# A change to a kernel

A Trainium2 kernel in raw Bass. Each change is traced through the code before it is run; then its result is given, and at the end why.

## The inputs

From the reference program:

~~~python
kernel_name = 'mk_gnn_preln_d2_gnn_r8_c543f5'
~~~

The reference program's inputs, by name, type and shape:

~~~text
x: float32 [12500, 128]
src: int32 [400000]
dst: int32 [400000]
edge_weight: float32 [400000]
L0_gnn_W1_w: float32 [128, 128]
L0_gnn_W1_b: float32 [128]
L1_gnn_W_self0: float32 [128, 128]
L1_gnn_W_neigh0: float32 [128, 128]
L1_gnn_b0: float32 [128]
L1_gnn_W_self1: float32 [128, 128]
L1_gnn_W_neigh1: float32 [128, 128]
L1_gnn_b1: float32 [128]
~~~

## The kernel

This version passes the check below. Parts that the changes do not touch are left out, as marked.

~~~python
from contextlib import ExitStack
import math
import numpy as np
import concourse.bass as bass
from concourse import mybir
P = 128
CHUNKS = 5
SUBS = 5
GROUP = P * CHUNKS
STEP = GROUP * SUBS
SLOTS = CHUNKS * SUBS
WIDE = 250
HALF = 7
ROW0 = 132
PARTS = 3
W0 = PARTS * P + 4
W1C = PARTS * P
EPS = 1e-5
SLOPE = 0.01
BANK = 512
STEPS = (50, 54, 57)
GROUPS = STEPS[0]
HEAD = GROUPS * P
TAIL_EDGE = 283264
RSUBS = 5
HOTS = 3
DEEP = 5
LAGS = 11
SIGMA = 5.0
TAIL_SIGMA = 4.0
MOST = 2
CENTRE = 98
VISITS_AT_ONCE = {1: 8, 2: 6}
AT_ONCE = 4
CHECKED_TO = 12
SOONER = (0, 3, 0)
BUILD_BANKS = (0, 1, 5)
LATE_BANKS = (4, 5)
FIRST_DUE = 150
EMPTY = 9
LATE = 2
ALU = mybir.AluOpType
ACT = mybir.ActivationFunctionType
AX = mybir.AxisListType
# ... lines 45 to 49 left out
def visits_of(a, n, n_nodes, n_edges, sigma=SIGMA):
    e = n_edges * (math.sqrt(min(a + n, n_nodes) / n_nodes) - math.sqrt(a / n_nodes))
    return math.ceil((e + sigma * math.sqrt(e)) / P)
def plan_batches(n_nodes, n_edges):
# ... lines 54 to 66 left out
    for n in reversed(ns):
        vs = [visits_of(a, n, n_nodes, n_edges)]
        for count in ((8, 28, 32, 60) if a == 0 else (P // 2, P // 2) if vs[0] * P > 384 else (P,)):
            batches.append((a, n, [visits_of(a + i * n, n, n_nodes, n_edges) for i in range(count)]))
            a += count * n
    for first, last in zip(STEPS, STEPS[1:]):
        for g in range(first, last, 2):
            batches.append((g * P, 2, [visits_of(g * P + i * 2, 2, n_nodes, n_edges) for i in range(P if g + 1 < last else P // 2)]))
    return batches
def plan_units(batches):
    units = []
    for k, (a, n, vs) in enumerate(batches):
        i = 0
        while i < len(vs):
            m = 1
            while i + m < len(vs) and (m + 1) * n <= AT_ONCE and (a + i * n) // P == (a + (i + m + 1) * n - 1) // P:
                m += 1
            units.append((k, i, m))
            i += m
    return units
def plan_hots(batches):
    hots = []
    for k, (a, n, vs) in enumerate(batches):
        b, most, deep = 0, VISITS_AT_ONCE[n], max(vs)
        while b < len(vs):
            v, m = vs[b], 1
            if v >= most:
                for j in range(0, v, most):
                    hots.append((k, b, 1, j, min(most, v - j)))
            else:
                while b + m < len(vs) and vs[b + m] == v and (v in (1, deep)) and (m + 1) * v <= most:
                    m += 1
                hots.append((k, b, m, 0, v))
            b += m
    return hots
def thirds(n, k):
    return (n + 2 - k) // 3
def program(nc, x, src, dst, W1, b1, Ws0, Wn0, c0, Ws1, Wn1, c1, out, n_nodes):
# ... lines 105 to 134 left out
    assert all(len(unit_groups[q]) == 1 and unit_groups[q][0] < CHECKED_TO for q in checked)
    visits_in = [sum(unit_visits[q] for q in units_of[g]) for g in range(STEPS[2])]
    starts_at = [int(a) for a in np.cumsum([0] + visits_in)]
    hots = plan_hots(batches)
    hots_to = [int(a) for a in np.cumsum([m * n for _, _, m, _, n in hots])]
# ... lines 140 to 143 left out
    assert all(batches[f[0]][1] == 2 for f in hots[hots_in[0]:])
    tails = tiles - GROUPS
    tail_visits = [visits_of((GROUPS + i) * P, P, n_nodes, n_edges, TAIL_SIGMA) for i in range(tails)]
    deepest_tail = max(tail_visits)
    subs = []
    for i, v in enumerate(tail_visits):
        m = -(-v // CHUNKS)
        at = [v * j // m for j in range(m + 1)]
        subs += [(i, a, b - a) for a, b in zip(at, at[1:])]
    subs_of = [[u for u, s in enumerate(subs) if s[0] == i] for i in range(tails)]
    n_subs = len(subs)
    tails_of = [tiles - n for n in STEPS]
    first_sub = [subs_of[STEPS[nth] - GROUPS][0] for nth in range(3)]
    steps_before = [sum(STEPS[:nth]) for nth in range(4)]
    tails_before = [sum(tails_of[:nth]) for nth in range(4)]
    subs_before = [sum(n_subs - f for f in first_sub[:nth]) for nth in range(4)]
    gathered_to, so_far = [], [0] * RSUBS
    for nth in range(3):
        for u in range(first_sub[nth], n_subs):
            m = subs_before[nth] + u - first_sub[nth]
            so_far[m % RSUBS] += subs[u][2]
            gathered_to.append(so_far[m % RSUBS])
    built_in = [{}, dict(zip((12, 23, 34, 45), range(STEPS[0], STEPS[1]))), dict(zip((14, 28, 42), range(STEPS[1], STEPS[2])))]
    due_at, tail_at, dense_at, order, rank_at, places = [], [], [], [], [], []
    for nth in range(3):
        steps = STEPS[nth]
        before_sub = [sum(n * max(1.0, 18 / tail_visits[i]) for i, _, n in subs[first_sub[nth]:u]) for u in range(n_subs)]
        due_at.append([int(FIRST_DUE + (steps * tiles - 8 - FIRST_DUE) * before_sub[u] / before_sub[-1]) for u in range(n_subs)])
        ends_at = {due_at[nth][subs_of[i][-1]] // tiles if nth else i + steps - tails_of[0]: i for i in range(steps - GROUPS, tails_of[0])}
        assert len(ends_at) == tails_of[nth] and min(ends_at) >= 2
        tail_at.append([ends_at.get(s) for s in range(steps)])
        if nth == 0:
            dense_at.append(list(range(steps)))
        else:
            kept = iter(dense_at[-1][:-3:-1] + dense_at[-1][:-2])
            dense_at.append([built_in[nth][s] if s in built_in[nth] else next(kept) for s in range(steps)])
        places.append(2 * steps + EMPTY)
        tile_at = [t for s in range(steps) for t in (dense_at[nth][s], None if tail_at[nth][s] is None else GROUPS + tail_at[nth][s])]
        tile_at[-2:-2] = [None] * EMPTY
        order.append([t for t in tile_at if t is not None])
        rank_at.append([None if t is None else order[nth].index(t) for t in tile_at])
    loads_to, stores_to, so_far = {}, {}, [[0, 0], [GROUPS // 2, GROUPS // 2]]
    for nth in range(1, 3):
        for s in range(2, STEPS[nth]):
            k = (s + nth) % 2
            if s in built_in[nth]:
                so_far[1][k] += nth == 1
                stores_to[built_in[nth][s]] = so_far[1][k]
            else:
                so_far[0][k] += 1
                loads_to[nth, s] = so_far[0][k]
    assert all(len(o) == tiles for o in order) and (n_edges - TAIL_EDGE) % P == 0
    table0 = nc.dram_tensor("table0", [rows, ROW0], F32).ap()
    table1 = nc.dram_tensor("table1", [rows, 2 * P], F32).ap()
    table2 = nc.dram_tensor("table2", [rows, 2 * P], F32).ap()
    hidden = nc.dram_tensor("hidden", [rows, P], F32).ap()
    parts0 = nc.dram_tensor("parts0", [rows, W0], BF16).ap()
    parts1 = nc.dram_tensor("parts1", [rows, W1C], BF16).ap()
    parts2 = nc.dram_tensor("parts2", [rows, W1C], BF16).ap()
    counts = nc.dram_tensor("counts", [STEPS[1], P, tiles * P], BF16).ap()
    records = nc.dram_tensor("records", [n_edges + pad, 2], F32).ap()
    ends_d = nc.dram_tensor("ends_d", [rows + 1], F32).ap()
    tail_d = [nc.dram_tensor(f"tail_d{k}", [n_edges - TAIL_EDGE + P * deepest_tail], I32).ap() for k in range(2)]
    tables = (table0, table1, table2)
    parts_of = (parts0, parts1, parts2)
    with ExitStack() as ctx:
        def sb(name, shape, dt=F32):
            return ctx.enter_context(nc.sbuf_tensor(name, shape, dt))
        def sem(name):
            return ctx.enter_context(nc.semaphore(name))
        C_COLS = tiles * P // 2
        XP_COLS = tiles * W0 // 2
        A_X = 2 * C_COLS
        A_RING = A_X + XP_COLS
        A_L = A_RING + RSUBS * CHUNKS * W0 // 2
        L_COLS = 4436
        A_K = A_L + L_COLS
        HOT_LOW = max(VISITS_AT_ONCE.values()) * P // 2
        HOT_COLS = HOT_LOW + max(n * m for n, m in VISITS_AT_ONCE.items()) * tiles // 2
        TAIL_COLS = tails * deepest_tail
        K_COLS = 4 * key_cols + keys // 2 + P // 2 + HOTS * HOT_COLS + P + 1280 + 2 * TAIL_COLS + RSUBS * CHUNKS * P // 2
        arena_cols = A_K + K_COLS
        arena = sb("arena", [P, arena_cols])
        def view(at, *shape, dt=F32, p=P):
            n = int(np.prod(shape))
            a = arena[0:p, at:at + (n if dt in (F32, I32) else (n + 1) // 2)]
            if dt != F32:
                a = a.bitcast(dt)[:, 0:n]
            names = "abcd"[:len(shape)]
            return a.rearrange(f"p ({' '.join(names)}) -> p {' '.join(names)}", **dict(zip(names, shape)))
# ... lines 234 to 263 left out
        S = view(at, RSUBS * CHUNKS, P, dt=BF16)
# ... lines 265 to 273 left out
        A_HOT = at
# ... lines 275 to 279 left out
        A_LAND = at
# ... lines 281 to 287 left out
        X = view(0, tiles, P)
# ... lines 289 to 302 left out
        def part(*shape, dt=F32, p=P):
            a = view(place[0], *shape, dt=dt, p=p)
            n = int(np.prod(shape))
            place[0] += n if dt in (F32, I32) else (n + 1) // 2
            return a
# ... lines 308 to 328 left out
        SPLIT_AT = 9 * HALF
# ... lines 330 to 343 left out
        ps = ctx.enter_context(nc.psum_tensor("ps", [P, 8, BANK], F32))
        def bank(k, a, b, p=P):
            return ps[0:p, k, a:b]
# ... lines 347 to 382 left out
        s_tailin = sem("s_tailin")
        s_tailcast = sem("s_tailcast")
        s_tailps = sem("s_tailps")
        s_tailrel = sem("s_tailrel")
        s_parts0 = sem("s_parts0")
        s_gather = [sem(f"s_gather{s}") for s in range(RSUBS)]
        s_S = sem("s_S")
        s_tail = sem("s_tail")
        s_ownA = sem("s_ownA")
        s_summed = sem("s_summed")
        s_c = [sem(f"s_c{k}") for k in range(2)]
        s_xp = [sem(f"s_xp{k}") for k in range(halves)]
        s_xfree = sem("s_xfree")
        s_agg = sem("s_agg")
        s_free = sem("s_free")
        s_aggt = sem("s_aggt")
        s_freet = sem("s_freet")
        s_tin = [sem(f"s_tin{k}") for k in range(DEEP)]
        s_xin = [sem(f"s_xin{k}") for k in range(DEEP)]
        s_chain = sem("s_chain")
        s_u = sem("s_u")
        s_ups = sem("s_ups")
        s_uT = sem("s_uT")
        s_w1 = sem("s_w1")
        s_w1free = sem("s_w1free")
        s_x1 = sem("s_x1")
        s_x1st = [sem(f"s_x1st{k}") for k in range(3)]
        s_var = sem("s_var")
        s_std = sem("s_std")
        s_shift = sem("s_shift")
        s_h = sem("s_h")
# ... lines 414 to 420 left out
        def load_flag(eng, k):
            eng.wait_ge(s_flag, k + 1)
            return eng.value_load(flags_i[0:1, k:k + 1], min_val=0, max_val=1)
        def tile_rows(t, table, width, count=HALF):
            return table[t * P:(t + count) * P, 0:width].rearrange("(t p) f -> p t f", p=P)
        def fed(nth, r):
            return nth * tiles + r
        def fed_x(nth, r):
            return (nth // 2) * tiles + r
        def at(nth, p):
            return rank_at[nth][p] if 0 <= p < places[nth] else None
        def ticks_of(nth, s):
            return range(2 * s, 2 * s + 2 if s < STEPS[nth] - 1 else places[nth])
        def unit_bank(q):
            return BUILD_BANKS[q % 3] if unit_groups[q][0] < GROUPS else LATE_BANKS[q % 2]
        def w1_bank(j):
            return bank(7, 2 * P, 3 * P) if j < 2 * GROUPS - 2 else bank(5, 0, P)
        def stage_of(nth, s):
            return (s + nth) % 2
        def stored(k, n):
            return 32 * thirds(n, k)
        def products_after(g, w):
            if g == 0 or w < 5:
                return 0
            return min(tiles, tiles * (w - 4) // max(1, visits_in[g] - 7))
        def hot_at(w):
            return next((i for i in range(len(hots)) if hots_to[i] - hots[i][2] * hots[i][4] >= w), len(hots))
        def during(w):
            return min(hot_at(w + 1) - 1 + HOTS, hots_in[0] - 1)
        def in_slot(g, part):
            return starts_at[g] + int(visits_in[g] * part)
        sub_after, ready_before, gather_at = {}, {}, {}
        take_before, settle_before, finish_before = {}, {}, {}
        for g in range(1, GROUPS):
            s = g - 1
            due = [] if tail_at[0][s] is None else subs_of[tail_at[0][s]]
            for e, n in enumerate(due):
                w = starts_at[g] + 14 + (visits_in[g] - 14) * e // len(due)
                sub_after.setdefault(w, []).append(n)
                ready_before.setdefault(hot_at(max(starts_at[g], w - 20)), []).append(n)
                gather_at.setdefault(max(starts_at[1], w - 40), []).append(n)
            for e in range(2):
                take_before.setdefault(during(starts_at[g] + 2 + 5 * e), []).append(2 * s + e)
                settle_before.setdefault(during(in_slot(g, 0.66 if e else 0.22)), []).append(2 * s + e)
                finish_before.setdefault(during(in_slot(g, 0.78 if e else 0.4)), []).append(2 * s + e)
        last_due = subs_of[tail_at[0][-1]]
        hots_before_batch = [next(i for i in range(len(hots)) if hots[i][0] == k) for k in range(n_batches)]
        key_before = {hots_before_batch[k] + min(5, sum(f[0] == k for f in hots) - 1): k + 1 for k in range(1, batches_to[0] - 1)}
        visit_at = [(q, b * batches[k][1] * tiles, j, batches[k][2][i + b]) for q, (k, i, m) in enumerate(units) for b in range(m) for j in range(batches[k][2][i + b])]
        hot_of = [(i, e) for i, (_, m, _, _, n) in enumerate([(f[0], f[2], 0, 0, f[4]) for f in hots]) for e in range(m * n)]
        CAST, TURN_DST, GET_DST, TURN_SRC, GET_SRC = 100, 180, 230, 260, 310
        turned = (10, 10, deepest_tail - 20)
        assert GET_SRC < visits_in[0] - 20 and tails * 10 <= BANK and 0 < turned[2] <= 10
        room_steps = sum(1 + sum(vs[i] != vs[i - 1] for i in range(1, len(vs))) for vs in [b[2] for b in batches] + [tail_visits])
        chunk_rank = [[max(order[nth].index(t) for t in range(c * HALF, (c + 1) * HALF)) for c in range(halves)] for nth in range(2)]
        chunk_order = [sorted(range(halves), key=lambda c: chunk_rank[nth][c]) for nth in range(2)]
        early = (halves - LATE) * HALF
        sequence = [(0, e) for e in range(early)] + [(1, e) for e in range(early // 2)] + [(0, e) for e in range(early, tiles)]
        sequence += [(1, e) for e in range(early // 2, tiles)] + [(s, e) for s in range(2, STEPS[2]) for e in range(tiles)]
        drain_after = ({10: [0], 18: [1], 26: [2], 50: [3, 4, 5], 58: [6], 66: [7]}, {18: [0, 1, 2], 26: [3], 34: [4]})
        last_ticks = [dict(zip((8, 28, 48, 62, 76, 82, 87, 91, 94, 96, 97), ticks_of(nth, STEPS[nth] - 1))) for nth in range(3)]
        ready_after = [[[] for _ in range(STEPS[nth])] for nth in range(3)]
        for nth in range(1, 3):
            for n in range(first_sub[nth] + RSUBS, n_subs):
                ready_after[nth][max(1, due_at[nth][n - RSUBS] // tiles)].append(n)
        turn_at = ({}, {240: batches_to[0], 436: batches_to[0] + 1}, {240: batches_to[1], 436: batches_to[1] + 1})
        turned_by = ({}, {2: batches_to[0], 4: batches_to[0] + 1}, {2: batches_to[1], 4: batches_to[1] + 1})
        assert batches_to == [n_batches - 4, n_batches - 2, n_batches] and len(last_ticks[0]) == EMPTY + 2 and at(1, 3) is None and at(2, 3) is None
        f_acc = view(0, max(rows, windows * WIDE))
        f_x = view(0, tiles, P)
# ... lines 491 to 535 left out
        F_PE, F_DVE, F_ACT, F_IN, F_ST = (5, 3, 1), (4, 2, 1), (5, 3, 0), (32, 16, 32), (32, 16, 16)
        def apart(eng):
            eng.sem_inc(s_apart[eng.engine])
        def gone(per, nth, t):
            return sum(per[:nth]) * tiles + per[nth] * t
        def start_general(eng):
            eng.sem_inc(s_fstart, 1)
            eng.wait_ge(s_fstart, 5)
        def general_sync(sp):
# ... lines 545 to 552 left out
            for nth in range(3):
                sp.wait_ge(s_fagg, nth + 1)
                for t in range(tiles):
                    rows_t = slice(t * P, (t + 1) * P)
                    if nth or t:
                        sp.wait_ge(s_fst, gone(F_ST, nth, t))
                    if nth == 0:
# ... lines 560 to 757 left out
        def _(sp):
# ... lines 759 to 793 left out
            def load_c(nth, s):
                k = stage_of(nth, s)
                sp.wait_ge(s_agg, steps_before[nth] + s - 1)
                if s - 2 in built_in[nth] and nth == 1:
                    sp.wait_ge(s_counts[k], 16 * stores_to[built_in[nth][s - 2]])
                sp.dma_start(stage[k].rearrange("p a n -> p (a n)"), counts[dense_at[nth][s]]).then_inc(s_c[k], 16)
            def load_tile(nth, r):
                n, m = fed(nth, r), fed_x(nth, r)
# ... lines 802 to 831 left out
            def load_next(nth, j):
                r = at(nth, j + 1)
                if j >= 1 and r is not None:
                    load_tile(nth, r)
            def load_first(nth):
                for p in range(2):
                    if at(nth, p) is not None:
                        load_tile(nth, at(nth, p))
            def load_ahead(nth, e):
                c = chunk_order[nth - 1][e]
                for k in range(3):
                    sp.wait_ge(s_pst[k], stored(k, (nth - 1) * tiles + chunk_rank[nth - 1][c] + 1))
                if e < halves - 1:
                    sp.wait_ge(s_xfree, (nth - 1) * (halves - 1) + e + 1)
                else:
                    sp.wait_ge(s_agg, steps_before[nth])
                sp.dma_start(Xp[:, c * HALF:(c + 1) * HALF, 0:W1C],
                             parts_of[nth][c * HALF * P:(c + 1) * HALF * P, :].rearrange("(t p) f -> p t f", p=P)).then_inc(s_xp[c], 16)
            def last_step(nth):
                for j in ticks_of(nth, STEPS[nth] - 1):
                    load_next(nth, j)
                for e in range(halves):
                    load_ahead(nth + 1, e)
            sp.wait_ge(s_recd, 32)
            sp.wait_ge(s_taild, 4 * 16)
            with sp.If(load_flag(sp, 0)):
# ... lines 858 to 872 left out
                for k in range(2):
                    sp.wait_ge(s_counts[k], 16 * (GROUPS // 2))
                for nth in range(1, 3):
                    for k in range(3):
# ... lines 877 to 920 left out
            def lows(k):
                m, deep = len(batches[k][2]), deepest[k]
                if k >= 2:
                    act.wait_ge(s_hot, hots_before_batch[k - 1])
                act.wait_ge(s_recps, k + 1)
                act.activation(low[:, k % 2, 0:deep * m, :].rearrange("p (b j) e -> p b j e", b=m),
                               bank(6, 0, deep * m).rearrange("p (j b) -> p b j", b=m).unsqueeze(3).to_broadcast([P, m, deep, 2]), ACT.Copy).then_inc(s_low, 1)
            def evict(q, k):
                a, b = unit_nodes[q]
                g = unit_groups[q][0]
                act.wait_ge(s_visit, visits_to[q])
                check = dict(accum_out=csum[:, checked.index(q):checked.index(q) + 1]) if q in checked else {}
                with nc.allow_low_precision(reason="whole numbers up to 256 are exact"):
                    act.activation(stage[k][:, :, a - g * P:b - g * P],
                                   ps[:, unit_bank(q), 0:(b - a) * tiles].rearrange("p (n a) -> p a n", n=b - a),
                                   ACT.Copy, **check).then_inc(s_evict, 1)
            def products_out(nth, j):
                r = at(nth, j - 9 + SOONER[nth])
                if r is not None and nth < 2:
                    n = nth * tiles + r
                    act.wait_ge(s_y, n + 1)
                    if n >= 3:
                        act.wait_ge(s_pst[n % 3], 32 * (n // 3))
                    act.activation(split[:, n % 3, 0:P], bank(7, 0, P), ACT.Copy)
                    act.activation(yS[:, n % 3, :], bank(7, 0, 2 * P), ACT.Copy).then_inc(s_yS, 1)
            def store_last(nth, j):
                r = at(nth, j - 4)
                if r is not None and nth == 0:
                    t = order[nth][r]
                    act.wait_ge(s_x1, r + 1)
                    act.dma_start(hidden[t * P:(t + 1) * P, :], x1[:, r % 3, :]).then_inc(s_x1st[r % 3], 16)
                r = at(nth, j - 10 + SOONER[nth])
                if r is not None and nth < 2:
                    n, t = nth * tiles + r, order[nth][r]
                    act.wait_ge(s_split, n + 1)
                    act.dma_start(parts_of[nth + 1][t * P:(t + 1) * P, :], split[:, n % 3, :]).then_inc(s_pst[n % 3], 16)
                    act.dma_start(tables[nth + 1][t * P:(t + 1) * P, P:2 * P], yS[:, n % 3, P:2 * P]).then_inc(s_pst[n % 3], 16)
# ... lines 958 to 971 left out
            def turned_u(nth, j):
                r = at(nth, j - 2)
                if r is not None and nth == 0:
                    act.wait_ge(s_ups, r + 1)
                    if r >= 2:
                        act.wait_ge(s_w1, r - 1)
                    act.activation(uT[:, r % 2, :], bank(4, 0, P), ACT.Copy).then_inc(s_uT, 1)
            def turned_h(nth, j):
                r = at(nth, j - 7 + SOONER[nth])
                if r is not None and nth < 2:
                    n = nth * tiles + r
                    act.wait_ge(s_hps, n + 1)
                    if n >= 2:
                        act.wait_ge(s_y, n - 1)
                    act.activation(hT[:, r % 2, :], bank(6, 0, P), ACT.Copy).then_inc(s_hT, 1)
            def deviation(nth, j):
                r = at(nth, j - 4)
                if r is not None and nth == 0:
                    act.wait_ge(s_var, r + 1)
                    if r >= 2:
                        act.wait_ge(s_shift, r - 1)
                    act.activation(tile_std[:, r % 2:r % 2 + 1], tile_mv[:, r % 2, 1:2], ACT.Sqrt, bias=eps_c[:, :]).then_inc(s_std, 1)
# ... lines 994 to 1040 left out
                def tick(nth, j):
                    if nth == 1 or j > 2 * GROUPS - 2:
                        store_last(nth, j - 1)
                    products_out(nth, j)
                    activate(nth, j)
                    turned_u(nth, j)
                    turned_h(nth, j)
                    deviation(nth, j)
# ... lines 1049 to 1068 left out
        def _(pool):
# ... lines 1070 to 1086 left out
            for t in range(tiles):
# ... lines 1088 to 1092 left out
                if t == 20:
                    done = 0
                    for k, (a, n, vs) in enumerate(batches):
                        pool.memset(room[:, k:k + 1], float(P * vs[0])).then_inc(s_room, 1)
                        done += 1
                        for i in range(1, len(vs)):
                            if vs[i] != vs[i - 1]:
# ... lines 1100 to 1102 left out
                                done += 1
                    pool.memset(tail_room, float(P * tail_visits[0])).then_inc(s_room, 1)
                    done += 1
                    for i in range(1, tails):
# ... lines 1107 to 1113 left out
            def land(k):
                pool.indirect_dma_start(landing[k][0:len(batches[k][2]), :, :].rearrange("p e k -> p (e k)"), None, records,
                                        bass.IndirectOffsetOnAxis(ap=first_edge[0:len(batches[k][2]), k:k + 1], axis=0)).then_inc(s_land[k % 3], 16)
            def gather(nth, n):
                m = subs_before[nth] + n - first_sub[nth]
                i, first, count = subs[n]
                if m >= RSUBS:
                    pool.wait_ge(s_tail, m - RSUBS + 1)
                for c in range(count):
                    pool.indirect_dma_start(ring[:, m % RSUBS * CHUNKS + c, 0:W0 if nth == 0 else W1C], None, parts_of[nth],
                                            bass.IndirectOffsetOnAxis(ap=tail_idx[:, i, first + c:first + c + 1], axis=0)).then_inc(s_gather[m % RSUBS], 16)
            with pool.If(load_flag(pool, 0)):
                pool.wait_ge(s_recd, 32)
# ... lines 1127 to 1159 left out
                for nth in range(1, 3):
# ... lines 1161 to 1163 left out
                    for k in range(3):
                        pool.wait_ge(s_pst[k], stored(k, nth * tiles))
                    for n in range(first_sub[nth], n_subs):
                        gather(nth, n)
            with pool.If(load_flag(pool, 1)):
                general_gpsimd(pool)
        @block.tensor
        def _(pe):
# ... lines 1172 to 1206 left out
            def turn_tail(part):
                chunk = 0
                for b, n in zip((2, 3, 7), turned):
                    for j in range(n):
                        t = pe.transpose(bank(b, j * tails, (j + 1) * tails), tail_f[0:tails, part, chunk * P:(chunk + 1) * P], ident[0:tails, 0:tails])
                        chunk += 1
                t.then_inc(s_tailps, 1)
            def subgroup(nth, n):
                m = subs_before[nth] + n - first_sub[nth]
                i, first, count = subs[n]
                i -= STEPS[nth] - GROUPS
                b, w = (3, W0) if nth == 0 else (2 + i % 2, W1C)
                if first == 0:
                    if nth == 0 and i:
                        pe.wait_ge(s_freet, i)
                    elif nth:
                        pe.wait_ge(s_free, GROUPS)
                        pe.wait_ge(s_freet, tails_before[nth] + i - 1)
                pe.wait_ge(s_S, m + 1)
                pe.wait_ge(s_gather[m % RSUBS], 16 * gathered_to[m])
                for c in range(count):
                    e = m % RSUBS * CHUNKS + c
                    t = pe.matmul(bank(b, 0, w), S[:, e, :], ring[:, e, 0:w], start=first + c == 0, stop=first + c == tail_visits[subs[n][0]] - 1, skip_group_check=True)
                t.then_inc(s_tail, 1)
                if first + count == tail_visits[subs[n][0]]:
                    pe.sem_inc(s_aggt, 1)
            w1_out, y_out = [0], [0]
            def w1_product(nth, j):
                r = at(nth, j - 3)
                if r is not None and nth == 0:
                    pe.wait_ge(s_uT, r + 1)
                    if r:
                        pe.wait_ge(s_w1free, r)
                    pe.wait_ge(s_yS, y_out[0])
                    pe.matmul(w1_bank(j), uT[:, r % 2, :], w_t[:, 0, :], start=True, stop=True).then_inc(s_w1, 1)
                    w1_out[0] = r + 1
            def small_products(nth, j):
                r = at(nth, j - 7 + SOONER[nth])
                if r is not None and nth < 2:
                    n = nth * tiles + r
                    pe.wait_ge(s_h, n + 1)
# ... lines 1248 to 1252 left out
                r = at(nth, j - 8 + SOONER[nth])
                if r is not None and nth < 2:
                    n = nth * tiles + r
                    pe.wait_ge(s_hT, n + 1)
# ... lines 1257 to 1262 left out
            def turn_u(nth, j):
                r = at(nth, j - 2)
                if r is not None and nth == 0:
                    pe.wait_ge(s_u, r + 1)
                    if r:
                        pe.wait_ge(s_uT, r)
                    pe.wait_ge(s_key, records_out[0])
                    pe.transpose(bank(4, 0, P), u[:, r % 2, :], ident[:, :]).then_inc(s_ups, 1)
                    turned_out[0] = r + 1
            def visit(w):
                q, c_0, j, v = visit_at[w]
                width = batches[units[q][0]][1] * tiles
                banks = 3 if unit_groups[q][0] < GROUPS else 2
                if w == visits_to[q] - unit_visits[q] and q >= banks:
                    pe.wait_ge(s_evict, evicts_to[q - banks])
                f, c = hot_of[w]
                if c == 0:
                    pe.wait_ge(s_hot, f + 1)
                pe.matmul(bank(unit_bank(q), c_0, c_0 + width), hot_low[f % HOTS][:, c * P:(c + 1) * P], hot_key[f % HOTS][:, c * width:(c + 1) * width],
                          start=j == 0, stop=j == v - 1, skip_group_check=True).then_inc(s_visit, 1)
            def product(nth, s, e):
# ... lines 1284 to 1314 left out
                if last and e in last_ticks[nth]:
                    turn_u(nth, last_ticks[nth][e])
                    w1_product(nth, last_ticks[nth][e])
                    small_products(nth, last_ticks[nth][e])
                elif not last and (nth == 0 or s >= 2):
                    if e == 20:
                        turn_u(nth, 2 * s)
# ... lines 1322 to 1329 left out
            with pe.If(load_flag(pe, 0)):
                turn_records(0)
                turn_records(1)
                seen = 0
                for g in range(GROUPS):
                    e = 0
                    for q in units_of[g]:
# ... lines 1337 to 1358 left out
                for e in range(tiles):
# ... lines 1360 to 1362 left out
                    product(0, GROUPS - 1, e)
                pe.wait_ge(s_evict, evicts_of[GROUPS - 1])
                for nth in range(1, 3):
                    n = first_sub[nth]
# ... lines 1367 to 1389 left out
        def _(dve):
            held = [0]
            def own(ins):
                held[0] += 1
                ins.then_inc(s_own, 1)
                dve.wait_ge(s_own, held[0])
# ... lines 1396 to 1421 left out
            def count_near(q):
                a, b = q * HALF, (q + 1) * HALF
                dve.wait_ge(s_neargot[q % 7], 16 * HALF * (q // 7 + 1))
                own(dve.tensor_tensor(below, near[q % 7], node_id[:, a:b].unsqueeze(2).to_broadcast([P, HALF, P]), ALU.is_le))
                dve.tensor_reduce(upto[:, a:b], below, AX.X, ALU.add).then_inc(s_counted, 1)
                dve.wait_ge(s_counted, q + 1)
            def statistics(q):
                for j in range(HALF):
                    d = dve.bn_stats(stats[:, j, :], X[:, q * HALF + j, :])
                own(d)
                for j in range(HALF):
                    d = dve.bn_aggr(mv[:, q * HALF + j, :], stats[:, j, :])
                own(d)
# ... lines 1435 to 1461 left out
            def scales(own, s_root_in, s_root):
                own(dve.tensor_scalar(root, deg, 1.0, None, ALU.max))
                own(dve.reciprocal(rdeg[:, :], root))
                dve.sem_inc(s_root_in, 1)
                dve.wait_ge(s_root, 1)
                own(dve.reciprocal(dinv[:, :], root))
# ... lines 1468 to 1475 left out
            scales(own, s_sqrt_in, s_sqrt)
            dve.sem_inc(s_sqrt_in, 1)
            own(dve.tensor_copy(dinv4[:, :, 0], dinv[:, :]))
            own(dve.tensor_tensor(dinv_rest, dinv[:, :], dinv4[:, :, 0], ALU.subtract))
# ... lines 1480 to 1485 left out
            def ownA(ins):
                heldA[0] += 1
                ins.then_inc(s_ownA, 1)
                dve.wait_ge(s_ownA, heldA[0])
            def keys_of(k):
                a, n, vs = batches[k]
                m, deep = len(vs), deepest[k]
                if k:
                    dve.wait_ge(s_key, k)
                if k >= 2:
                    dve.wait_ge(s_hot, hots_before_batch[k - 1])
                ownA(dve.tensor_scalar(block_key[:, 0:m], iota_w[:, 0:m], float(n * tiles), float(a * tiles + CENTRE), ALU.mult, ALU.add))
                dve.wait_ge(s_recps, k + 1)
                dve.tensor_tensor(key[:, k % 2, 0:deep * m, :].rearrange("p (b j) e -> p b j e", b=m),
                                  bank(4, 0, deep * m).rearrange("p (j b) -> p b j", b=m).unsqueeze(3).to_broadcast([P, m, deep, 2]),
                                  block_key[:, 0:m].unsqueeze(2).unsqueeze(3).to_broadcast([P, m, deep, 2]), ALU.subtract).then_inc(s_key, 1)
            def one_hots(f):
                k, b, m, j, n = hots[f]
                deep, width, visits = deepest[k], batches[k][1] * tiles, m * n
                c = b * deep + j
                at_c = slice(c, c + visits) if m == 1 or n == deep else slice(c, c + (m - 1) * deep + 1, deep)
                if hots[f - 1][0] != k or f == 0:
                    dve.wait_ge(s_key, k + 1)
                    dve.wait_ge(s_low, k + 1)
                if f >= HOTS:
                    dve.wait_ge(s_visit, hots_to[f - HOTS])
                dve.tensor_tensor(hot_low[f % HOTS][:, 0:visits * P].rearrange("p (v f e) -> p v f e", v=visits, e=2),
                                  low[:, k % 2, at_c, :].unsqueeze(2).to_broadcast([P, visits, P // 2, 2]),
                                  iota_l.rearrange("p (f e) -> p f e", e=2).unsqueeze(1).to_broadcast([P, visits, P // 2, 2]), ALU.is_equal)
                dve.tensor_tensor(hot_key[f % HOTS][:, 0:visits * width].rearrange("p (v f e) -> p v f e", v=visits, e=2),
                                  key[:, k % 2, at_c, :].unsqueeze(2).to_broadcast([P, visits, width // 2, 2]),
                                  iota_k[:, 0:width].rearrange("p (f e) -> p f e", e=2).unsqueeze(1).to_broadcast([P, visits, width // 2, 2]),
                                  ALU.is_equal).then_inc(s_hot, 1)
            def split_table(n):
                k, a, b = n % 2, n * HALF, (n + 1) * HALF
                dve.wait_ge(s_tout, n + 1)
                full = tout[:, k, :, 0:P]
                one, two, three = (Xp[:, a:b, j * P:(j + 1) * P] for j in range(PARTS))
                dve.tensor_copy(Xp[:, a:b, PARTS * P:W0], dinv4[:, a:b, :])
                ownA(dve.tensor_copy(one, full))
                ownA(dve.tensor_tensor(rest, full, one, ALU.subtract))
                ownA(dve.tensor_copy(two, rest))
                dve.tensor_tensor(three, rest, two, ALU.subtract).then_inc(s_split0, 1)
                dve.wait_ge(s_split0, n + 1)
            def ready(nth, n):
                m = subs_before[nth] + n - first_sub[nth]
                i, first, count = subs[n]
                e = m % RSUBS * CHUNKS
                if m >= RSUBS:
                    dve.wait_ge(s_tail, m - RSUBS + 1)
                dve.tensor_tensor(S[:, e:e + count, :].rearrange("p c (f e) -> p c f e", e=2),
                                  tail_rel[:, i, first:first + count, :].unsqueeze(2).to_broadcast([P, count, P // 2, 2]),
                                  iota_l.rearrange("p (f e) -> p f e", e=2).unsqueeze(1).to_broadcast([P, count, P // 2, 2]), ALU.is_equal).then_inc(s_S, 1)
            def tail_columns(part):
                dve.wait_ge(s_tailps, part + 1)
                if part == 0:
                    dve.wait_ge(s_key, sum(f <= hot_at(GET_DST) for f in key_before) + 2)
                    ownA(dve.tensor_scalar(block_key[:, 0:tails], iota_w[:, 0:tails], float(P), float(HEAD), ALU.mult, ALU.add))
                chunk = 0
# ... lines 1545 to 1555 left out
            def then(ins):
                chain[0] += 1
                ins.then_inc(s_chain, 1)
                dve.wait_ge(s_chain, chain[0])
            def take(nth, j):
                r = at(nth, j - 2)
                if r is None:
                    return
                t, n, e = order[nth][r], nth * tiles + r, r % 2
                i3, x3 = fed(nth, r), fed_x(nth, r)
                if t < STEPS[nth]:
                    s = dense_at[nth].index(t)
                    b = 2 if nth == 0 else s % 2
                    dve.wait_ge(s_agg, steps_before[nth] + s + 1)
                else:
                    i = t - STEPS[nth]
                    b = 3 if nth == 0 else 2 + i % 2
                    dve.wait_ge(s_aggt, tails_before[nth] + i + 1)
                if nth == 0:
                    dve.tensor_reduce(s0[:, t:t + 1], bank(b, PARTS * P, PARTS * P + 3), AX.X, ALU.add)
                if n:
                    dve.wait_ge(s_u, n)
                then(dve.tensor_reduce(agg, bank(b, 0, PARTS * P).rearrange("p (k f) -> p f k", k=PARTS), AX.X, ALU.add))
                dve.sem_inc(s_free if t < STEPS[nth] else s_freet, 1)
                dve.wait_ge(s_tin[i3 % DEEP], 16 * (i3 // DEEP + 1))
                if nth == 0 and r >= 2:
                    dve.wait_ge(s_ups, r - 1)
                if nth == 1 and r >= 2:
                    dve.wait_ge(s_h, n - 1)
                if nth == 2 and r >= 2:
                    dve.wait_ge(s_out[e], 16 * (r // 2))
                if nth == 0:
                    dve.tensor_tensor(s0b[:, t:t + 1], s0[:, t:t + 1], dinv[:, t:t + 1], ALU.mult)
                    dve.tensor_tensor(u[:, e, :], tin[:, i3 % DEEP, 0:P], agg, ALU.mult).then_inc(s_u, 1)
                elif nth == 1:
                    dve.scalar_tensor_tensor(u[:, e, :], agg, rdeg[:, t:t + 1], tin[:, i3 % DEEP, 0:P], ALU.mult, ALU.add).then_inc(s_u, 1)
                else:
                    then(dve.scalar_tensor_tensor(v, agg, rdeg[:, t:t + 1], tin[:, i3 % DEEP, 0:P], ALU.mult, ALU.add))
                    dve.wait_ge(s_xin[x3 % DEEP], 16 * (x3 // DEEP + 1))
                    dve.tensor_tensor(u[:, e, :], v, xin[:, x3 % DEEP, :], ALU.add).then_inc(s_u, 1)
            def settle(j):
                r = at(0, j - 4)
                if r is None:
                    return
                t, e = order[0][r], r % 2
                dve.wait_ge(s_w1, r + 1)
                then(dve.scalar_tensor_tensor(v, bias0[:, :], s0b[:, t:t + 1], w1_bank(j - 1), ALU.mult, ALU.add))
                dve.sem_inc(s_w1free, 1)
                then(dve.scalar_tensor_tensor(v, tin[:, r % DEEP, 0:P], s0[:, t:t + 1], v, ALU.mult, ALU.add))
                then(dve.scalar_tensor_tensor(v, v, SLOPE, v, ALU.mult, ALU.max))
                dve.wait_ge(s_xin[r % DEEP], 16 * (r // DEEP + 1))
                if r >= 3:
                    dve.wait_ge(s_x1st[r % 3], 16 * (r // 3))
                    dve.wait_ge(s_h, r - 2)
                dve.tensor_tensor(x1[:, r % 3, :], v, xin[:, r % DEEP, :], ALU.add).then_inc(s_x1, 1)
                dve.wait_ge(s_x1, r + 1)
                if r >= 2:
                    dve.wait_ge(s_std, r - 1)
                then(dve.bn_stats(stats[:, e, :], x1[:, r % 3, :]))
                dve.bn_aggr(tile_mv[:, e, :], stats[:, e, :]).then_inc(s_var, 1)
            def finish(j):
                r = at(0, j - 5)
                if r is None:
                    return
                e = r % 2
                dve.wait_ge(s_std, r + 1)
                if r >= 2:
                    dve.wait_ge(s_h, r - 1)
                then(dve.reciprocal(tile_rstd[:, e:e + 1], tile_std[:, e:e + 1]))
                dve.scalar_tensor_tensor(tile_shift[:, e:e + 1], tile_mv[:, e, 0:1], -1.0, tile_rstd[:, e:e + 1], ALU.mult, ALU.mult).then_inc(s_shift, 1)
            def split_tile(nth, j):
                r = at(nth, j - 10 + SOONER[nth])
                if r is None:
                    return
                n = nth * tiles + r
                dve.wait_ge(s_yS, n + 1)
                a, b, c = (split[:, n % 3, k * P:(k + 1) * P] for k in range(PARTS))
                dve.tensor_tensor(yS[:, n % 3, P:2 * P], yS[:, n % 3, P:2 * P], bias12[:, nth, :], ALU.add)
                then(dve.tensor_tensor(left, yS[:, n % 3, 0:P], a, ALU.subtract))
                then(dve.tensor_copy(b, left))
                dve.tensor_tensor(c, left, b, ALU.subtract).then_inc(s_split, 1)
                dve.wait_ge(s_split, n + 1)
            def tick(nth, j):
                if nth == 0:
                    settle(j)
                take(nth, j)
                if nth == 0:
                    finish(j)
                if nth < 2:
                    split_tile(nth, j)
            with dve.If(load_flag(dve, 0)):
                keys_of(0)
                keys_of(1)
                for n in range(halves):
                    split_table(n)
                dve.wait_ge(s_iotak, 1)
                for f in range(hots_in[0]):
                    if f in key_before:
                        keys_of(key_before[f])
                    if f == hot_at(CAST):
                        dve.wait_ge(s_tailin, 32)
                        ownA(dve.tensor_copy(tail_f[0:tails, 0, :], tail_in[0:tails, 0, :]))
                        dve.tensor_copy(tail_f[0:tails, 1, :], tail_in[0:tails, 1, :]).then_inc(s_tailcast, 1)
                    if f == hot_at(GET_DST):
                        tail_columns(0)
                    if f == hot_at(GET_SRC):
                        tail_columns(1)
                    for j in take_before.get(f, []):
                        take(0, j)
                    for n in ready_before.get(f, []):
                        ready(0, n)
                    for j in settle_before.get(f, []):
                        settle(j)
                    for j in finish_before.get(f, []):
                        finish(j)
                        split_tile(0, j)
                    if f == hot_at(starts_at[CHECKED_TO + 1]):
                        dve.wait_ge(s_evict, evicts_to[checked[-1]])
                        ownA(dve.tensor_reduce(worst[:, :], csum[:, :], AX.X, ALU.max))
                        dve.sem_inc(s_summed, 1)
                    one_hots(f)
                for n in last_due:
                    ready(0, n)
                for nth in range(3):
                    for s in range(GROUPS - 1 if nth == 0 else 0, STEPS[nth]):
                        for j in ticks_of(nth, s):
                            tick(nth, j)
                        if s in turned_by[nth]:
                            keys_of(turned_by[nth][s])
                        if s + 1 in built_in[nth]:
                            g = built_in[nth][s + 1]
                            for f in range(hot_at(starts_at[g]), hot_at(starts_at[g + 1])):
                                one_hots(f)
                        for n in ready_after[nth][s]:
                            ready(nth, n)
                    for j in range(places[nth], places[nth] + LAGS):
                        tick(nth, j)
                    for n in range(first_sub[nth + 1], first_sub[nth + 1] + RSUBS) if nth < 2 else []:
                        ready(nth + 1, n)
                dve.wait_ge(s_all, 2)
# ... lines 1696 to 1701 left out
_INS = ["x", "src", "dst", "L0_gnn_W1_w", "L0_gnn_W1_b", "L1_gnn_W_self0", "L1_gnn_W_neigh0", "L1_gnn_b0",
        "L1_gnn_W_self1", "L1_gnn_W_neigh1", "L1_gnn_b1"]
def kernel(**inputs):
# ... lines 1705 to 1711 left out
    for name in _INS:
# ... lines 1713 to 1716 left out
        args.append(nc.dram_tensor(f"in_{name}", a.shape, mybir.dt.from_np(a.dtype), kind="ExternalInput").ap())
    args.append(nc.dram_tensor("out", (rows, P), F32, kind="ExternalOutput").ap())
# ... lines 1719 to 1722 left out
~~~

## The check

Each version is built for the chip and then run in the instruction-level simulator with its race detector on. The run must end, and the outputs must be finite and agree with the reference within bounds. A version can fail by a data race, a semaphore race, a deadlock, NaN or inf, wrong values, a read of memory that it has not written, or a refusal by the build. The simulator fills memory that was never written with NaN and refuses most reads of bytes that still belong to an earlier tile.

## Change 1, to the kernel above

~~~diff
--- before.py
+++ after.py
@@ -178,7 +178,8 @@
             kept = iter(dense_at[-1][:-3:-1] + dense_at[-1][:-2])
             dense_at.append([built_in[nth][s] if s in built_in[nth] else next(kept) for s in range(steps)])
         places.append(2 * steps + EMPTY)
-        tile_at = [t for s in range(steps) for t in (dense_at[nth][s], None if tail_at[nth][s] is None else GROUPS + tail_at[nth][s])]
+        pairs = [(dense_at[nth][s], None if tail_at[nth][s] is None else GROUPS + tail_at[nth][s]) for s in range(steps)]
+        tile_at = [t for pair in pairs for t in (pair if nth else pair[::-1])]
         tile_at[-2:-2] = [None] * EMPTY
         order.append([t for t in tile_at if t is not None])
         rank_at.append([None if t is None else order[nth].index(t) for t in tile_at])
@@ -455,14 +456,15 @@
             s = g - 1
             due = [] if tail_at[0][s] is None else subs_of[tail_at[0][s]]
             for e, n in enumerate(due):
-                w = starts_at[g] + 14 + (visits_in[g] - 14) * e // len(due)
+                w = starts_at[g] + 1 + 2 * e if e < 2 else in_slot(g, 0.3 + 0.45 * (e - 2) / (len(due) - 3))
                 sub_after.setdefault(w, []).append(n)
-                ready_before.setdefault(hot_at(max(starts_at[g], w - 20)), []).append(n)
+                ready_before.setdefault(hot_at(max(starts_at[1], w - 20)), []).append(n)
                 gather_at.setdefault(max(starts_at[1], w - 40), []).append(n)
             for e in range(2):
-                take_before.setdefault(during(starts_at[g] + 2 + 5 * e), []).append(2 * s + e)
+                take_before.setdefault(during(starts_at[g] + 1 if e else in_slot(s, 0.85)), []).append(2 * s + e)
                 settle_before.setdefault(during(in_slot(g, 0.66 if e else 0.22)), []).append(2 * s + e)
                 finish_before.setdefault(during(in_slot(g, 0.78 if e else 0.4)), []).append(2 * s + e)
+        take_before.setdefault(during(in_slot(GROUPS - 1, 0.85)), []).append(2 * GROUPS - 2)
         last_due = subs_of[tail_at[0][-1]]
         hots_before_batch = [next(i for i in range(len(hots)) if hots[i][0] == k) for k in range(n_batches)]
         key_before = {hots_before_batch[k] + min(5, sum(f[0] == k for f in hots) - 1): k + 1 for k in range(1, batches_to[0] - 1)}
@@ -1638,7 +1640,8 @@
             def tick(nth, j):
                 if nth == 0:
                     settle(j)
-                take(nth, j)
+                if nth or j >= 2 * GROUPS:
+                    take(nth, j)
                 if nth == 0:
                     finish(j)
                 if nth < 2:
@@ -1676,6 +1679,7 @@
                     one_hots(f)
                 for n in last_due:
                     ready(0, n)
+                take(0, 2 * GROUPS - 1)
                 for nth in range(3):
                     for s in range(GROUPS - 1 if nth == 0 else 0, STEPS[nth]):
                         for j in ticks_of(nth, s):
~~~

### Trace

1. The diff, hunk by hunk.
- Hunk 1: for `nth == 0` each pair in `tile_at` is reversed, tail tile at place 2s, dense tile at 2s+1. Touches `order[0]`, `rank_at[0]`, `at(0, p)`, `chunk_rank[0]`.
- Hunk 2: new visit numbers `w` for the tail subgroups (bank 3, `s_S`, `s_gather`, `s_tail`, `s_aggt`, `s_freet`); new floor for `ready_before`; new positions in `take_before`; one more entry, j = 98.
- Hunk 3: the vector `tick` skips `take(0, j)` for j < 100.
- Hunk 4: `take(0, 99)` after the `last_due` readies.

2. Places for nth 0. `ends_at` has key `i + steps - tails_of[0]`; with T = `tails_of[0]`, tail tiles sit at steps 50−T to 49, and `min(ends_at) >= 2`. `CENTRE = 98` suggests `tiles` = 98, T = 48, first tail at step 2. After the change: place 2s is tail(s), place 2s+1 is dense(s) for s ≤ 48. The nine `None` go in before the last two, so places 98 to 106 are empty, 107 is tail(49), 108 is dense(49). `take(0, j)` handles place j−2: even j = 2s+2 takes tail(s), odd j = 2s+3 takes dense(s).

3. Is every take issued once, in rank order? The g loop gives j = 2s and 2s+1 for s = 0..48, so j = 0..97; j = 98 is the new entry, j = 99 hunk 4, j ≥ 100 the ticks (`ticks_of(0, 49)` is 98..108, then 109..119). Positions: j = 2s at 0.85 of slot s, j = 2s+1 at the start of slot s+1, j = 2s+2 at 0.85 of slot s+1. The order rises, so `dve.wait_ge(s_u, n)` is always met by the previous take. No take is lost or doubled.

4. Tail subgroups. Tail(s) has its `w` in slot g = s+1: e = 0, 1 at `starts_at[g]` + 1 and + 3, the rest from 0.3 to 0.75 of the slot. Can `len(due) - 3` be zero? `turned` implies `deepest_tail` of 21 to 30. With `TAIL_EDGE` near E·sqrt(6400/N) and N near 12500, E is near 400000; the last full tile has e ≈ 2050, so ceil((2050 + 181)/128) = 18 visits and ceil(18/5) = 4 subgroups. The divisor is at least 1. Take of tail(s) is j = 2s+2 at 0.85 of slot s+1 and waits `s_aggt`; the last subgroup is at 0.75 of that slot. Bank 3 reuse: `pe.wait_ge(s_freet, i)` at `starts_at[g+1] + 1` is met by that take, which is earlier on the vector queue. `ready` waits `s_tail >= m - 4`, five subgroups back, at an earlier `w`. This chain closes.

5. Dense takes. Dense(s) was at place 2s, j = 2s+2, taken near `starts_at[s+2] + 2`. It is now j = 2s+3 = 2(s+1)+1, at `during(starts_at[s+2] + 1)`. Same point within one visit, so `s_agg` and `s_free` on bank 2 keep their pattern. Dense(48) is j = 99, taken after all `one_hots` and the `last_due` readies and before `tick(0, 98)`; it frees bank 2 for `product(0, GROUPS - 1, e)`.

6. Consumers of a take. `turn_u(0, j)` handles place j−2 and waits `s_u >= r+1`. The print shows `turn_u(nth, 2 * s)` at `e == 20` of step s. By `products_after(g, w)` step s runs in slot s+1; `take(0, 2s)` now sits at 0.85 of slot s, earlier than before. `take(0, 2s+1)` moves from +7 to +1 of slot s+1. Both come earlier, so the tensor engine waits less.

7. Does an earlier take wait on something placed later? `take(0, 2s)` at 0.85 of slot s, rank r at place 2s−2.
- `s_ups >= r-1`: `turn_u` of place 2s−4, tick 2s−2, at e = 20 of step s−1, early in slot s. Met.
- `take(0, 2s+1)` needs `turn_u` of place 2s−3, tick 2s−1, step s−1, slot s. Met before slot s+1.
- `s_tin[i3 % 5]`: `load_next(0, j)` loads place j+1, so place 2s−2 loads at tick 2s−3. Five ranks back is place 2s−7 at the latest, read by `settle(2s-3)` at 0.66 of slot s−1, and finished by `finish(2s-2)` at 0.4 of slot s. Both precede 0.85 of slot s on the vector queue.
The waits inside `load_tile` are left out, as are most of `product` and the visit loop.

8. Buffers written by the moved takes. `u[:, e, :]` is overwritten only after `s_ups >= r-1`, the transpose of rank r−2. `agg` is rewritten after `s_u >= n`, which fires on the multiply that read it. `s0` and `s0b` are per tile column; `settle` reads them after `s_w1`, which descends from `s_u`, attached to the vector instruction following both writes, with `then(...)` and the `s_u` producer between. `tin` is read after its `s_tin` wait. The PSUM reads of banks 2 and 3 follow `s_agg` or `s_aggt`, and `s_free`/`s_freet` follow `then(...)`. All these guards count ranks, not positions, so the swap leaves them matched.

9. `w1_bank(j)` turns to bank 5 at j ≥ 98. `w1_product(0, 98)` handles place 95, now dense(47), before tail(47); both exist, so the same ticks use bank 5. `settle(99)` reads `w1_bank(98)`, the same bank. Tick 98 is issued from `last_ticks` at e = 8 of the last step, after all visits of the first pass.

10. The last step. Tensor ticks at e = 8, 28, 48, … are 98, 99, 100, … 108. Tick 98 needs `take(0, 98)`, tail(48), issued at 0.85 of slot 49; its subgroups end at 0.75 of slot 49. `during` caps at `hots_in[0] - 1`, so the entry is reached by the f loop. Tick 99 needs `take(0, 99)`, already ahead of the vector ticks; that take needs `s_ups` for place 95, tick 97, in slot 49. The `last_due` readies before it wait on `s_tail`: the first four or five are met by tail(48); any later one needs the first `last_due` subgroup, which waits `s_freet` from `take(0, 98)`, now earlier than those readies. Where the tensor engine issues `last_due` relative to its `s_free` wait is not printed; the last tail tile has 3 subgroups, fewer than `RSUBS`, so its readies need nothing from it. The drain: `take(0, 109)` is tail(49), `take(0, 110)` dense(49); the vector side waits on `s_aggt` then `s_agg`, and `LAGS = 11` reaches place 108 for `j - 10` at j = 118 ≤ 119.

11. A cycle through `one_hots`? `take(0, 2s)` at `during(w)` sits before hot `hot_at(w+1) - 1 + 3`; the tensor engine can run all visits of earlier hots, which includes w and the subgroup at 0.75. `gather_at` for e = 0, 1 falls 40 visits before slot g; `gather` waits `s_tail >= m - 4`, a subgroup of the previous tail tile at or before 0.75 of its slot, or earlier. For e = 0 behind a tile with 4 subgroups, m−5 lies two tiles back. No wait points forward.

12. Weighing. Every printed guard is by rank or count and survives the swap; no cycle was found in the printed lines. The riskiest new access is `take(0, 98)` and its even siblings reading bank 3 earlier, closed by `dve.wait_ge(s_aggt, tails_before[nth] + i + 1)`, with the next write held by `pe.wait_ge(s_freet, i)`. The remaining risk is a deadlock through unprinted waits in `load_tile`, the gather loop or the drain ticks. The forecast is a pass.

Verdict before the run: it passes the check (chance of passing: 66 in 100).

### Result

The version failed with a data race.

~~~text
PsumBankConflict: PSUM bank conflict (core 0): DVE READ(ps) and the earlier PE WRITE(ps) both use PSUM bank 3, partitions 0-31, and nothing orders them: the earlier instruction is PE instruction #10987 and engine DVE is only synchronized with PE instructions through #10970.
Prior Instruction I-37450 :  PE Matmult out=[dt.float32@ps_set+1536:[[4096, 128], [1, 388]]] in=[dt.bfloat16@arena_set+64664:[[102304, 128], [1, 388]], dt.bfloat16@arena_set+86804:[[102304, 128], [1, 128]]] start_tensor_calc=False stop_tensor_calc=True tile_size=(128, 128) tile_position=(0, 0)  update:S[s_tail]++1
Current Instruction I-62849 : DVE TensorReduce wait:S[s_aggt]>=47 out=[dt.float32@s0_set+96:[[98, 128], [1, 1]]] in=[dt.float32@ps_set+1920:[[4096, 128], [1, 3]]] op=AluOpType.add axis=AxisListType.X 
~~~

## Trying a fix

The DVE reads bank 3, columns 384 to 386, for s0 column 96: take(0, 98) of tail(48), behind s_aggt >= 47. The unordered PE write is a subgroup's stopping matmul, #10987, which raises s_tail; DVE knows PE only through #10970. `pe.sem_inc(s_aggt, 1)` is a separate sequencer instruction, so it does not prove that matmul complete. Before, a dense tile's s_agg wait or later s_visit and s_w1 waits likely covered it. The reversed pair and the added `2 * GROUPS - 2` entry remove that: `during` caps at hots_in[0] - 1, so the s_visit wait falls further back. The read needs completion of the last subgroup: wait for its s_tail count.

~~~diff
--- before.py
+++ after.py
@@ -1574,4 +1574,5 @@
                     b = 3 if nth == 0 else 2 + i % 2
                     dve.wait_ge(s_aggt, tails_before[nth] + i + 1)
+                    dve.wait_ge(s_tail, subs_before[nth] + subs_of[t - GROUPS][-1] - first_sub[nth] + 1)
                 if nth == 0:
                     dve.tensor_reduce(s0[:, t:t + 1], bank(b, PARTS * P, PARTS * P + 3), AX.X, ALU.add)
~~~

The added count is m + 1 of the tile's last subgroup, raised by the stopping matmul itself, so both bank 3 reads follow every write of the group, in all three passes. Later s_tail increments follow the counted ones on the same engine. No new cycle arises, since s_aggt already required that matmul's issue. The remaining risks are a dense take whose s_agg increment, in left-out lines, is equally loose, or a deadlock in the last ticks that the race hid. Chance of passing: 82 in 100.

The patched version passed the check.

The run confirms that waiting for the last subgroup's `s_tail` count orders the read; the patched version was not run on a chip. This cures the fault and gives up nothing of the change; the kept `s_aggt` wait is redundant for this order. "both bank 3 reads" holds for the first pass only: in the later passes the take reads bank 2 or 3 (`2 + i % 2`), once.

## Why change 1 failed

The Trainium skill, page "PSUM — Partial Sum Buffer", states the deciding rule: an increment on a sequencer instruction waits only for earlier matmuls to be dispatched, while one attached to a matmul fires on its completion.

The bare increment also stands in the passing kernel. There, tail takes in the hot loop sat at `during(starts_at[g] + 7)`, a slot later, when `one_hots` had waited on `s_visit` for later matmuls, and matmuls complete in order.

A chip is exposed too: the same page says overlapping access to one bank and quadrant raises an error and gives wrong reads (not run).

The trace in hindsight. Step 8 said "The PSUM reads of banks 2 and 3 follow `s_agg` or `s_aggt`", and step 12 called the riskiest access "closed by `dve.wait_ge(s_aggt, tails_before[nth] + i + 1)`". The access was the right one, but the wait was accepted without quoting its increment.

Step 4's "This chain closes" tested only for deadlock. Step 8's "guards count ranks, not positions" is false for bank 3: in the hot loop the real guards were the `s_agg` wait of the dense take just ahead, which the swap removed, and a positional one, the `s_visit` wait in `one_hots`. Step 12's "Every printed guard is by rank or count and survives the swap" is false for the same reason.

Step 10 saw that "`during` caps at `hots_in[0] - 1`" but asked only whether the entry is reached. It did not ask which matmuls `hots_to[f - HOTS]` then covers: at the cap, the last four hots are outside the latest wait. Step 11 placed the even takes before hot `hot_at(w+1) - 1 + 3`, left the cap out, and showed only that the tensor engine can reach the subgroup, not that the take waits for its completion. The patched version supplies that wait.

Step 4's 18 visits concern the last full tile; the last tile, with fewer, is `last_due` and outside that loop.

To carry over. When a change moves a PSUM read earlier, look up the increment behind its wait. If it is a bare `sem_inc` after the matmul, find the attached semaphore that really ordered the read and recount it at the new position, capped last trips included, or wait for the count that the last matmul itself raises.
